# A change to a kernel

A Trainium2 kernel in raw Bass. Each change is traced through the code before it is run; then its result is given, and at the end why.

## The inputs

From the reference program:

~~~python
kernel_name = 'mk_dlrm_tower_d1_rec_r8_5bc315'
~~~

The reference program's inputs, by name, type and shape:

~~~text
r_dense_features: float32 [512, 128]
ids: int32 [512, 26]
tbl_0: float32 [12500, 128]
tbl_1: float32 [1000, 128]
tbl_2: float32 [1250, 128]
tbl_3: float32 [12500, 128]
tbl_4: float32 [125000, 128]
tbl_5: float32 [1250, 128]
tbl_6: float32 [12500, 128]
tbl_7: float32 [12500, 128]
tbl_8: float32 [1250, 128]
tbl_9: float32 [1000, 128]
tbl_10: float32 [1000, 128]
tbl_11: float32 [1000, 128]
tbl_12: float32 [1250, 128]
tbl_13: float32 [1250, 128]
tbl_14: float32 [1250, 128]
tbl_15: float32 [1000, 128]
tbl_16: float32 [1250, 128]
tbl_17: float32 [12500, 128]
tbl_18: float32 [1250, 128]
tbl_19: float32 [1250, 128]
tbl_20: float32 [1250, 128]
tbl_21: float32 [1000, 128]
tbl_22: float32 [1000, 128]
tbl_23: float32 [1250, 128]
tbl_24: float32 [1250, 128]
tbl_25: float32 [1000, 128]
W_top1: float32 [607, 512]
b_top1: float32 [512]
W_top2: float32 [512, 256]
b_top2: float32 [256]
W_top3: float32 [256, 1]
~~~

## The kernel

This version passes the check below.

~~~python
import concourse.bass as bass
from concourse import mybir
from contextlib import ExitStack
F32 = mybir.dt.float32
F32R = mybir.dt.float32r
I32 = mybir.dt.int32
ACT = mybir.ActivationFunctionType
ALU = mybir.AluOpType
P = 128
B = 512
TILES = B // P
ROWS = [12500, 1000, 1250, 12500, 125000, 1250, 12500, 12500, 1250, 1000, 1000, 1000, 1250,
        1250, 1250, 1000, 1250, 12500, 1250, 1250, 1250, 1000, 1000, 1250, 1250, 1000]
NTAB = len(ROWS)
NF = NTAB + 1
SLOTS = 32
ONE_HOT = [1, 9, 10, 11, 2, 15, 5, 21, 22, 25]
GATHERED = [f for f in range(NTAB) if f not in ONE_HOT]
KP = P
CHUNKS = [-(-ROWS[f] // P) for f in ONE_HOT]
MAXC = max(CHUNKS)
CHUNK0 = [sum(CHUNKS[:i]) for i in range(len(ONE_HOT) + 1)]
NOH, NG = len(ONE_HOT), len(GATHERED)
SLOT_FEATURE = [0] + [f + 1 for f in GATHERED] + [f + 1 for f in ONE_HOT]
GROUP, GROUPS_AHEAD = 4, 5
GROUPS = [list(range(a, min(a + GROUP, NG))) for a in range(0, NG, GROUP)]
NGR = len(GROUPS)
NG_COL = NF
QUADS = P // 32
Q = P // QUADS
CHUNK_Q = 8
NCH = Q // CHUNK_Q
FLAT_W = NF - 1
FLAT = NF * FLAT_W
BAND = 14
BAND_ROWS = NF
NBAND = BAND_ROWS * BAND
KT, KR = 3, 9 * BAND
ONE_AT = NBAND - BAND
assert KT * KR == NBAND and BAND_ROWS * NF - BAND < FLAT + BAND
def band_pair(n):
    if n >= ONE_AT:
        return (NF - 1, n - ONE_AT - 1) if n > ONE_AT else None
    row, e = divmod(n, BAND)
    return divmod(NF * (row + 1) - BAND + e, FLAT_W)
HALVES, HB = 2, B // 2
H1, H2 = 512, 256
N1, N2 = H1 // P, H2 // P
K1 = KT + 1
OH_RING, IDS_RING = 8, 4
WARM_UP = 9
def pair_rows_of_w1():
    rows, seen = [], set()
    for k in range(KT):
        for pair in [band_pair(n) for n in range(k * KR, (k + 1) * KR)] + [None] * (P - KR):
            row = None
            if pair and pair[0] != pair[1]:
                i, j = sorted(SLOT_FEATURE[s] for s in pair)
                if (i, j) not in seen:
                    seen.add((i, j))
                    row = P + i * NF - i * (i + 1) // 2 + (j - i - 1)
            rows.append(row)
    assert len(seen) == NF * (NF - 1) // 2
    return rows
BIAS_ROW = ONE_AT // KR * P + ONE_AT % KR
ACT_CHUNK = [(i, c) for i in range(NOH) for c in ((4, 8) if CHUNKS[i] > 8 else (5,))]
DVE_CHUNK = [(i, c) for i in range(NOH) for c in range(CHUNKS[i]) if (i, c) not in ACT_CHUNK]
def chunks_made(chunks, i):
    return len([k for k in chunks if k[0] <= i])
PIECES = [[(0, 4), (4, CHUNKS[0])]] + [[(0, c)] for c in CHUNKS[1:]]
def pieces_split(i, c=None):
    return sum(len(p) for p in PIECES[:i]) + len([p for p in PIECES[i] if c is None or p[0] <= c])
ALL_GROUPS = [(t, g) for t in range(TILES) for g in range(NGR)]
FIRST_TABLE = 1
EARLY = ALL_GROUPS[:NOH - FIRST_TABLE]
REST = {t: [(t, g) for g in range(NGR) if (t, g) not in EARLY] for t in range(TILES)}
AFTER_TABLES = [g for t in range(TILES) for g in REST[t]]
assert len(AFTER_TABLES) == 7
BESIDE_GRAM = {0: [None, None, AFTER_TABLES[0], None], 1: [None, AFTER_TABLES[1], None, None],
               2: [AFTER_TABLES[3], None, None, AFTER_TABLES[4]], 3: []}
AFTER_DENSE, AFTER_LAYER2, LAST_GROUPS = AFTER_TABLES[2:3], AFTER_TABLES[5:6], AFTER_TABLES[6:]
def looks(ks):
    return [("group", *k) for k in ks if k]
LOOK_ORDER = [("dense",)] + looks(EARLY) + looks(BESIDE_GRAM[0]) + looks(BESIDE_GRAM[1])
LOOK_ORDER += [("turn", 0)] + looks(AFTER_DENSE) + [("turn", 1)] + looks(BESIDE_GRAM[2])
LOOK_ORDER += [("layer2", 0, n) for n in range(N2)] + looks(AFTER_LAYER2) + [("turn", 2)] + looks(LAST_GROUPS)
LOOK_ORDER += [("turn", 3)] + [("layer2", 1, n) for n in range(N2)]
LOOK = {what: n for n, what in enumerate(LOOK_ORDER)}
assert FIRST_TABLE == 1 and all(("group", *k) in LOOK for k in ALL_GROUPS)
def look_on_act(what):
    return what[0] == "layer2" or (what[0] == "group" and what[2] % 2 == 1)
LOOK_ACT = [w for w in LOOK_ORDER if look_on_act(w)]
LOOK_DVE = [w for w in LOOK_ORDER if not look_on_act(w)]
LATE_ORDER = [("table", i) for i in range(NOH)]
for _h in range(HALVES):
    LATE_ORDER += [("layer1", _h, 0), ("layer1", _h, 1), ("layer3", _h)]
LATE = {what: n for n, what in enumerate(LATE_ORDER)}
def late_on_act(what):
    return what[0] == "table"
LATE_ACT = [w for w in LATE_ORDER if late_on_act(w)]
LATE_DVE = [w for w in LATE_ORDER if not late_on_act(w)]
ROWS_OUT = 3 * 32 + NF
def build(nc, dense, ids_rows, ids_bcast, tables, padded, w1, w2, b2, w3, out):
    with ExitStack() as ctx:
        def sb(name, shape, dt=F32):
            return ctx.enter_context(nc.sbuf_tensor(name, shape, dt))
        def sem(name):
            return ctx.enter_context(nc.semaphore(name))
        idx = sb("idx", [P, TILES, NTAB], I32)
        ids = sb("ids", [P, IDS_RING, B], I32)
        row0 = {c: sb(f"row_of_partition_{c}", [P, c]) for c in sorted(set(CHUNKS))}
        x_rows = sb("x_rows", [P, TILES, P])
        e_rows = sb("e_rows", [P, GROUPS_AHEAD, GROUP, P])
        table = sb("table", [P, 2, MAXC, P])
        table_hi = sb("table_hi", [P, 2, MAXC, P], F32R)
        table_lo = sb("table_lo", [P, 2, MAXC, P], F32R)
        onehot = sb("onehot", [P, OH_RING, B], F32R)
        distance = sb("distance", [P, 2, B])
        eT = sb("eT", [P, B, SLOTS])
        x_hi = sb("x_hi", [P, B], F32R)
        x_lo = sb("x_lo", [P, B], F32R)
        dots = sb("dots", [P, 2, NG_COL, Q])
        flip = sb("flip", [P, NG_COL, Q])
        flat = sb("flat", [P, NF - BAND + NF * (BAND_ROWS - 1)])
        band = sb("band", [P, 2, NBAND])
        pT_hi = sb("pT_hi", [P, KT, HB], F32R)
        pT_lo = sb("pT_lo", [P, KT, HB], F32R)
        w1_raw = sb("w1_raw", [P, K1 + 1, H1])
        w1_hi = sb("w1_hi", [P, K1, H1], F32R)
        w1_lo = table_lo[:, :, :, :].rearrange("p a c d -> p (a c d)")[:, 0:K1 * H1].rearrange(
            "p (k n) -> p k n", n=H1)
        w2_raw = sb("w2_raw", [P, N1, H2])
        w2_hi = sb("w2_hi", [P, N1, H2], F32R)
        w2_lo = onehot[:, 4:6, :].rearrange("p a (k n) -> p (a k) n", n=H2)
        w3_sb = sb("w3_sb", [P, N2])
        b2_sb = sb("b2_sb", [P, N2])
        h1_hi = onehot[:, 0:2, :].rearrange("p a (k b) -> p (a k) b", b=HB)
        h1_lo = onehot[:, 2:4, :].rearrange("p a (k b) -> p (a k) b", b=HB)
        h2 = sb("h2", [P, N2, HB])
        y = sb("y", [1, B])
        ident = sb("ident", [P, P])
        one_col = sb("one_col", [P, P])
        look = ctx.enter_context(nc.psum_tensor("look", [P, 2, B], F32))
        gram = ctx.enter_context(nc.psum_tensor("gram", [P, 2, CHUNK_Q, P], F32))
        late = ctx.enter_context(nc.psum_tensor("late", [P, 2, B], F32))
        idx_in = sem("idx_in")
        ids_in = [sem(f"ids_in{k}") for k in range(IDS_RING)]
        table0_in = [sem(f"table0_in{k}") for k in range(2)]
        table_in = [sem(f"table_in{k}") for k in range(2)]
        x_in = sem("x_in")
        w_in = sem("w_in")
        rows_in = [[sem(f"rows_in{t}_{g}") for g in range(NGR)] for t in range(TILES)]
        y_out = sem("y_out")
        ident_ready = sem("ident_ready")
        row0_ready = sem("row0_ready")
        pads_ready = sem("pads_ready")
        hi_ready = sem("hi_ready")
        lo_ready = sem("lo_ready")
        distance_ready = sem("distance_ready")
        dots_zero = sem("dots_zero")
        flip_ready = sem("flip_ready")
        flat_ready = sem("flat_ready")
        band_ready = sem("band_ready")
        band_one = sem("band_one")
        act_warm = sem("act_warm")
        onehot_act = sem("onehot_act")
        onehot_dve = sem("onehot_dve")
        onehot_used = sem("onehot_used")
        look_full = sem("look_full")
        look_act = sem("look_act")
        look_dve = sem("look_dve")
        x_hi_ready = sem("x_hi_ready")
        w_sum = sem("w_sum")
        w_hi = sem("w_hi")
        w_lo = sem("w_lo")
        gram_full = sem("gram_full")
        dots_act = sem("dots_act")
        dots_dve = sem("dots_dve")
        late_full = sem("late_full")
        late_act = sem("late_act")
        late_dve = sem("late_dve")
        pT_hi_ready = sem("pT_hi_ready")
        h1_hi_ready = sem("h1_hi_ready")
        block = ctx.enter_context(nc.Block())
        def wait_look_done(eng, what):
            if look_on_act(what):
                eng.wait_ge(look_act, LOOK_ACT.index(what) + 1)
            else:
                eng.wait_ge(look_dve, LOOK_DVE.index(what) + 1)
        def wait_look_full(eng, what):
            eng.wait_ge(look_full, LOOK[what] + 1)
        def wait_late_done(eng, what):
            if late_on_act(what):
                eng.wait_ge(late_act, LATE_ACT.index(what) + 1)
            else:
                eng.wait_ge(late_dve, LATE_DVE.index(what) + 1)
        def wait_late_full(eng, what):
            eng.wait_ge(late_full, LATE[what] + 1)
        def wait_onehot_free(eng, free):
            if free < 0:
                return
            k = max(a for a in range(NOH) if CHUNK0[a] <= free)
            if free == CHUNK0[k + 1] - 1:
                wait_late_full(eng, ("table", k))
            else:
                eng.wait_ge(onehot_used, free + 1 - k)
        @block.sync
        def _(sp):
            def load_table(i):
                c = CHUNKS[i]
                if i >= 2:
                    sp.wait_ge(lo_ready, pieces_split(i - 2))
                sp.dma_start(table[0:KP, i % 2, 0:c, :],
                             padded[i].rearrange("(p c) d -> p c d", c=c)).then_inc(table_in[i % 2], 16)
            def load_ids(i):
                if i >= IDS_RING:
                    sp.wait_ge(onehot_dve, chunks_made(DVE_CHUNK, i - IDS_RING))
                    sp.wait_ge(onehot_act, chunks_made(ACT_CHUNK, i - IDS_RING))
                sp.dma_start(ids[:, i % IDS_RING, :], ids_bcast[ONE_HOT[i]:ONE_HOT[i] + 1, :].to_broadcast([P, B])
                             ).then_inc(ids_in[i % IDS_RING], 16)
            load_ids(0)
            for k, (a, c) in enumerate(PIECES[0]):
                sp.dma_start(table[0:KP, 0, a:c, :], padded[0].rearrange(
                    "(p c) d -> p c d", c=CHUNKS[0])[:, a:c, :]).then_inc(table0_in[k], 16)
            load_ids(1)
            load_table(1)
            sp.dma_start(x_rows[:, :, :], dense.rearrange("(t p) d -> p t d", p=P)).then_inc(x_in, 16)
            load_ids(2)
            load_ids(3)
            for i in range(2, NOH):
                load_table(i)
                if i + 2 < NOH:
                    load_ids(i + 2)
                if i == NOH - 1:
                    sp.dma_start(w1_raw[:, :, :], w1).then_inc(w_in, 16)
                    sp.dma_start(w2_raw[:, :, :], w2).then_inc(w_in, 16)
                    sp.dma_start(b2_sb[:, :], b2).then_inc(w_in, 16)
                    sp.dma_start(w3_sb[:, :], w3).then_inc(w_in, 16)
            wait_late_done(sp, ("layer3", HALVES - 1))
            sp.dma_start(out, y[:, :]).then_inc(y_out, 16)
            sp.wait_ge(y_out, 16)
        @block.gpsimd
        def _(pool):
            for c in sorted(row0):
                pool.iota(row0[c][:, :], pattern=[[1, c]], base=0, channel_multiplier=c,
                          allow_small_or_imprecise_dtypes=True).then_inc(row0_ready, 1)
            pool.memset(one_col[:, :], 1.0).then_inc(ident_ready, 1)
            pool.wait_ge(ident_ready, 1)
            pool.affine_select(out=ident[:, :], in_=one_col[:, :], compare_op=ALU.is_equal, fill=0.0,
                               base=0, pattern=[[-1, P]], channel_multiplier=1).then_inc(ident_ready, 1)
            pool.wait_ge(idx_in, 16)
            for t, g in ALL_GROUPS:
                n = t * NGR + g
                if n >= GROUPS_AHEAD:
                    wait_look_full(pool, ("group", *ALL_GROUPS[n - GROUPS_AHEAD]))
                for s in GROUPS[g]:
                    f = GATHERED[s]
                    pool.indirect_dma_start(
                        out=e_rows[:, n % GROUPS_AHEAD, s % GROUP, :], out_offset=None, in_=tables[f][:, :],
                        in_offset=bass.IndirectOffsetOnAxis(ap=idx[:, t, f:f + 1], axis=0)
                    ).then_inc(rows_in[t][g], 16)
        eT_flat = eT[:, :, :].rearrange("d b s -> d (b s)")
        @block.tensor
        def _(pe):
            def look_bank(what):
                n = LOOK[what]
                if n >= 2:
                    wait_look_done(pe, LOOK_ORDER[n - 2])
                return look[:, n % 2, :]
            def late_bank(what):
                n = LATE[what]
                if n >= 2:
                    wait_late_done(pe, LATE_ORDER[n - 2])
                return late[:, n % 2, :]
            def turn_dense():
                pe.wait_ge(ident_ready, 2)
                pe.wait_ge(x_in, 16)
                bank = look_bank(("dense",))
                for t in range(TILES):
                    last = pe.transpose(bank[:, t * P:(t + 1) * P], x_rows[:, t, :], ident[:, :])
                last.then_inc(look_full, 1)
            def one_hot_product(i):
                bank = late_bank(("table", i))
                for c in range(CHUNKS[i]):
                    if c in [a for a, _ in PIECES[i]]:
                        pe.wait_ge(hi_ready, pieces_split(i, c))
                        pe.wait_ge(lo_ready, pieces_split(i, c))
                    if (i, c) in ACT_CHUNK:
                        pe.wait_ge(onehot_act, ACT_CHUNK.index((i, c)) + 1)
                    else:
                        pe.wait_ge(onehot_dve, DVE_CHUNK.index((i, c)) + 1)
                    hot = onehot[0:KP, (CHUNK0[i] + c) % OH_RING, :]
                    pe.matmul(bank, table_hi[0:KP, i % 2, c, :], hot, start=c == 0, stop=False)
                    last = pe.matmul(bank, table_lo[0:KP, i % 2, c, :], hot, start=False, stop=c == CHUNKS[i] - 1)
                    if c < CHUNKS[i] - 1:
                        last.then_inc(onehot_used, 1)
                last.then_inc(late_full, 1)
            def turn_group(t, g):
                bank = look_bank(("group", t, g))
                pe.wait_ge(rows_in[t][g], 16 * len(GROUPS[g]))
                for k, s in enumerate(GROUPS[g]):
                    last = pe.transpose(bank[:, k * P:(k + 1) * P], e_rows[:, (t * NGR + g) % GROUPS_AHEAD, k, :], ident[:, :])
                last.then_inc(look_full, 1)
            def gram_tile(t):
                upto = LOOK["group", t, NGR - 1]
                if t == 0:
                    wait_late_done(pe, ("table", NOH - 1))
                    pe.wait_ge(pads_ready, 1)
                pe.wait_ge(look_act, len([w for w in LOOK_ACT if LOOK[w] <= upto]))
                pe.wait_ge(look_dve, len([w for w in LOOK_DVE if LOOK[w] <= upto]))
                for c in range(NCH):
                    n = t * NCH + c
                    if n >= 2:
                        pe.wait_ge(dots_act, n - 1)
                        pe.wait_ge(dots_dve, n - 1)
                    for q in range(CHUNK_Q):
                        b = t * P + (c * CHUNK_Q + q) * QUADS
                        last = pe.matmul(gram[0:ROWS_OUT, n % 2, q, 0:QUADS * NG_COL],
                                         eT_flat[:, b * SLOTS:b * SLOTS + ROWS_OUT],
                                         eT[:, b:b + QUADS, 0:NG_COL], start=True, stop=True)
                    last.then_inc(gram_full, 1)
                    if c < len(BESIDE_GRAM[t]) and BESIDE_GRAM[t][c]:
                        turn_group(*BESIDE_GRAM[t][c])
            def turn_pairs(t):
                bank = look_bank(("turn", t))
                pe.wait_ge(band_ready, 2 * (t + 1))
                for k in range(KT):
                    last = pe.transpose(bank[0:KR, k * P:(k + 1) * P], band[:, t % 2, k * KR:(k + 1) * KR], ident[:, :])
                last.then_inc(look_full, 1)
            def layer1_out(bank, n):
                return bank[:, (n % 2) * HB:(n % 2 + 1) * HB]
            def layer1_dense(h):
                if h == 0:
                    pe.wait_ge(w_hi, K1)
                    pe.wait_ge(w_lo, K1)
                cols = slice(h * HB, (h + 1) * HB)
                for i in range(2):
                    bank = late_bank(("layer1", h, i))
                    for n in (2 * i, 2 * i + 1):
                        o, rows = layer1_out(bank, n), slice(n * P, (n + 1) * P)
                        pe.matmul(o, w1_hi[:, KT, rows], x_hi[:, cols], start=n % 2 == 0, stop=False,
                                  skip_group_check=True)
                        pe.matmul(o, w1_lo[:, KT, rows], x_hi[:, cols], start=False, stop=False,
                                  skip_group_check=True)
                        pe.matmul(o, w1_hi[:, KT, rows], x_lo[:, cols], start=False, stop=False,
                                  skip_group_check=True)
            def layer1_pairs(h):
                def products(i, weights, pairs, last_of_bank):
                    bank = late[:, LATE["layer1", h, i] % 2, :]
                    for n in (2 * i, 2 * i + 1):
                        rows = slice(n * P, (n + 1) * P)
                        for k in range(KT):
                            for w in weights:
                                last = pe.matmul(layer1_out(bank, n), w[0:KR, k, rows], pairs[0:KR, k, :], start=False,
                                                 stop=last_of_bank and k == KT - 1, skip_group_check=True)
                    return last
                for i in range(2):
                    if i == 0:
                        pe.wait_ge(pT_hi_ready, 2 * (h + 1))
                    products(i, (w1_hi, w1_lo), pT_hi, False)
                    if i == 0:
                        wait_look_done(pe, ("turn", 2 * h + 1))
                    products(i, (w1_hi,), pT_lo, True).then_inc(late_full, 1)
            def layer2(h):
                if h == 0:
                    pe.wait_ge(w_hi, K1 + N1)
                    pe.wait_ge(w_lo, K1 + N1)
                banks = [look_bank(("layer2", h, n)) for n in range(N2)]
                def step(n, k):
                    o = banks[n][:, 0:HB]
                    rows = slice(n * P, (n + 1) * P)
                    pe.matmul(o, w2_hi[:, k, rows], h1_hi[:, k, :], start=k == 0, stop=False)
                    pe.matmul(o, w2_hi[:, k, rows], h1_lo[:, k, :], start=False, stop=False)
                    return pe.matmul(o, w2_lo[:, k, rows], h1_hi[:, k, :], start=False, stop=k == N1 - 1)
                wait_late_done(pe, ("layer1", h, 0))
                for n in range(N2):
                    for k in (0, 1):
                        step(n, k)
                wait_late_done(pe, ("layer1", h, 1))
                for n in range(N2):
                    for k in (2, 3):
                        last = step(n, k)
                    last.then_inc(look_full, 1)
            def layer3(h):
                bank = late_bank(("layer3", h))
                for k in range(N2):
                    wait_look_done(pe, ("layer2", h, k))
                    last = pe.matmul(bank[0:1, 0:HB], w3_sb[:, k:k + 1], h2[:, k, :], start=k == 0, stop=k == N2 - 1)
                last.then_inc(late_full, 1)
            def groups(ks):
                for k in ks:
                    turn_group(*k)
            pe.wait_ge(ident_ready, 2)
            for _ in range(WARM_UP):
                pe.matmul(gram[:, 0, 0, :], ident[:, :], ident[:, :], start=True, stop=True)
            for i in range(NOH):
                one_hot_product(i)
                if i >= FIRST_TABLE:
                    turn_group(*EARLY[i - FIRST_TABLE])
                else:
                    turn_dense()
            gram_tile(0)
            gram_tile(1)
            turn_pairs(0)
            layer1_dense(0)
            groups(AFTER_DENSE)
            turn_pairs(1)
            layer1_pairs(0)
            gram_tile(2)
            layer2(0)
            groups(AFTER_LAYER2)
            turn_pairs(2)
            layer3(0)
            layer1_dense(1)
            groups(LAST_GROUPS)
            gram_tile(3)
            turn_pairs(3)
            layer1_pairs(1)
            layer2(1)
            layer3(1)
        def group_copy(eng, copy, t, g, done):
            what = ("group", t, g)
            n = len(GROUPS[g])
            wait_look_full(eng, what)
            s = 1 + GROUPS[g][0]
            copy(eT[:, t * P:(t + 1) * P, s:s + n],
                 look[:, LOOK[what] % 2, 0:n * P].rearrange("d (f b) -> d b f", f=n)).then_inc(done, 1)
        def dots_copy(copy, t, c, j):
            n = t * NCH + c
            rows = slice(32 * j, min(32 * j + 32, ROWS_OUT))
            q0 = c * CHUNK_Q
            return copy(dots[rows, t % 2, :, q0:q0 + CHUNK_Q],
                        gram[rows, n % 2, :, j * NG_COL:(j + 1) * NG_COL].rearrange("f q g -> f g q"))
        def turned(t):
            cols = slice(t % 2 * P, (t % 2 + 1) * P)
            src = look[0:KR, LOOK["turn", t] % 2, 0:KT * P].rearrange("p (k j q) -> p k j q", k=KT, j=QUADS)
            return [src] + [x[0:KR, :, cols].rearrange("p k (q j) -> p k j q", j=QUADS) for x in (pT_hi, pT_lo)]
        def w_piece(k):
            if k < K1:
                return w1_raw[:, k, :], w1_hi[:, k, :], w1_lo[:, k, :]
            return w2_raw[:, k - K1, :], w2_hi[:, k - K1, :], w2_lo[:, k - K1, :]
        @block.scalar
        def _(act):
            def copy(dst, src):
                return act.activation(dst, src, ACT.Copy)
            def split_hi(i):
                if i >= 2:
                    wait_late_full(act, ("table", i - 2))
                for k, (a, c) in enumerate(PIECES[i]):
                    if i == 0:
                        act.wait_ge(table0_in[k], 16)
                    else:
                        act.wait_ge(table_in[i % 2], 16 * (i // 2 + i % 2))
                    copy(table_hi[0:KP, i % 2, a:c, :], table[0:KP, i % 2, a:c, :]).then_inc(hi_ready, 1)
            def one_hot(i, c):
                n = ACT_CHUNK.index((i, c))
                free = CHUNK0[i] + c - OH_RING
                act.activation(distance[0:KP, n % 2, :], ids[0:KP, i % IDS_RING, :], ACT.Abs,
                               bias=row0[CHUNKS[i]][0:KP, c:c + 1], scale=-1.0).then_inc(distance_ready, 1)
                wait_onehot_free(act, free)
                act.wait_ge(distance_ready, n + 1)
                act.activation(onehot[0:KP, (free + OH_RING) % OH_RING, :], distance[0:KP, n % 2, :], ACT.Relu,
                               bias=1.0, scale=-1.0).then_inc(onehot_act, 1)
            def table_copy(i):
                wait_late_full(act, ("table", i))
                copy(eT[:, :, 1 + NG + i], late[:, LATE["table", i] % 2, :]).then_inc(late_act, 1)
            act.dma_start(idx[:, :, :], ids_rows).then_inc(idx_in, 16)
            act.wait_ge(band_one, 1)
            copy(distance[0:1, 0, 0:1], band[0:1, 0, ONE_AT:ONE_AT + 1]).then_inc(act_warm, 1)
            act.wait_ge(row0_ready, len(row0))
            split_hi(0)
            def groups(ks):
                for k in ks:
                    if look_on_act(("group", *k)):
                        group_copy(act, copy, *k, look_act)
            def one_hots(i):
                act.wait_ge(ids_in[i % IDS_RING], 16 * (i // IDS_RING + 1))
                for a, c in ACT_CHUNK:
                    if a == i:
                        one_hot(i, c)
            act.wait_ge(act_warm, 1)
            one_hots(0)
            for i in range(NOH):
                if i + 1 < NOH:
                    split_hi(i + 1)
                if i == 1:
                    wait_look_full(act, ("dense",))
                    bank = look[:, LOOK["dense",] % 2, :]
                    copy(eT[:, :, 0], bank)
                    copy(x_hi[:, :], bank).then_inc(x_hi_ready, 1)
                if i >= 1:
                    table_copy(i - 1)
                if i - 1 >= FIRST_TABLE:
                    groups([EARLY[i - 1 - FIRST_TABLE]])
                if i + 1 < NOH:
                    one_hots(i + 1)
            table_copy(NOH - 1)
            groups(EARLY[-1:])
            act.wait_ge(w_in, 16 * 4)
            act.wait_ge(w_sum, 1)
            def dots_tile(t):
                if t >= 2:
                    act.wait_ge(flip_ready, t - 1)
                for c in range(NCH):
                    act.wait_ge(gram_full, t * NCH + c + 1)
                    dots_copy(copy, t, c, 0)
                    dots_copy(copy, t, c, 1).then_inc(dots_act, 1)
                    groups([k for k in BESIDE_GRAM[t][c:c + 1] if k])
                    if t < 2:
                        raw, hi, _ = w_piece(t * NCH + c)
                        copy(hi, raw).then_inc(w_hi, 1)
            def turn_hi(t):
                if t == 2:
                    wait_late_full(act, ("layer1", 0, 1))
                wait_look_full(act, ("turn", t))
                src, hi, _ = turned(t)
                copy(hi, src).then_inc(pT_hi_ready, 1)
            def h1_split(h):
                if h:
                    wait_look_full(act, ("layer2", h - 1, N2 - 1))
                for i in range(2):
                    wait_late_full(act, ("layer1", h, i))
                    act.activation(h1_hi[:, 2 * i:2 * i + 2, :], late[:, LATE["layer1", h, i] % 2, :].rearrange(
                        "n (k b) -> n k b", k=2), ACT.Relu).then_inc(h1_hi_ready, 1)
            def h2_relu(h):
                if h:
                    wait_late_full(act, ("layer3", h - 1))
                for n in range(N2):
                    wait_look_full(act, ("layer2", h, n))
                    act.activation(h2[:, n, :], look[:, LOOK["layer2", h, n] % 2, 0:HB],
                                   ACT.Relu, bias=b2_sb[:, n:n + 1]).then_inc(look_act, 1)
            dots_tile(0)
            dots_tile(1)
            turn_hi(0)
            groups(AFTER_DENSE)
            turn_hi(1)
            h1_split(0)
            dots_tile(2)
            h2_relu(0)
            groups(AFTER_LAYER2)
            turn_hi(2)
            groups(LAST_GROUPS)
            dots_tile(3)
            turn_hi(3)
            h1_split(1)
            h2_relu(1)
        @block.vector
        def _(dve):
            copy = dve.tensor_copy
            def split_lo(i):
                for a, c in PIECES[i]:
                    dve.wait_ge(hi_ready, pieces_split(i, a))
                    dve.tensor_tensor(table_lo[0:KP, i % 2, a:c, :], table[0:KP, i % 2, a:c, :],
                                      table_hi[0:KP, i % 2, a:c, :].bitcast(F32), ALU.subtract
                                      ).then_inc(lo_ready, 1)
            def one_hot(i, c):
                n = CHUNK0[i] + c
                wait_onehot_free(dve, n - OH_RING)
                dve.tensor_scalar(onehot[0:KP, n % OH_RING, :], ids[0:KP, i % IDS_RING, :],
                                  row0[CHUNKS[i]][0:KP, c:c + 1], None, ALU.is_equal).then_inc(onehot_dve, 1)
            dve.memset(band[:, :, ONE_AT:ONE_AT + 1], 1.0).then_inc(band_one, 1)
            dve.memset(eT[:, :, NF:SLOTS], 0.0).then_inc(pads_ready, 1)
            dve.wait_ge(row0_ready, len(row0))
            def groups(ks):
                for k in ks:
                    if not look_on_act(("group", *k)):
                        group_copy(dve, copy, *k, look_dve)
            def one_hots(i, mine):
                for c in mine:
                    one_hot(i, c)
            mine = [c for a, c in DVE_CHUNK if a == 0]
            dve.wait_ge(ids_in[0], 16)
            one_hots(0, mine[:2])
            split_lo(0)
            one_hots(0, mine[2:])
            for i in range(NOH):
                if i + 1 < NOH:
                    split_lo(i + 1)
                    dve.wait_ge(ids_in[(i + 1) % IDS_RING], 16 * ((i + 1) // IDS_RING + 1))
                    one_hots(i + 1, [c for a, c in DVE_CHUNK if a == i + 1])
                if i == 1:
                    dve.wait_ge(x_hi_ready, 1)
                    dve.tensor_tensor(x_lo[:, :], look[:, LOOK["dense",] % 2, :], x_hi[:, :].bitcast(F32),
                                      ALU.subtract).then_inc(look_dve, 1)
                if i == 2:
                    dve.memset(dots[3 * 32:, :, :, :], 0.0).then_inc(dots_zero, 1)
                if i - 1 >= FIRST_TABLE:
                    groups([EARLY[i - 1 - FIRST_TABLE]])
            dve.wait_ge(w_in, 16 * 4)
            dve.tensor_tensor(w1_raw[:, KT, :], w1_raw[:, KT, :], w1_raw[:, KT + 1, :], ALU.add
                              ).then_inc(w_sum, 1)
            groups(EARLY[-1:])
            def dots_tile(t):
                if t == 0:
                    dve.wait_ge(dots_zero, 1)
                for c in range(NCH):
                    dve.wait_ge(gram_full, t * NCH + c + 1)
                    dots_copy(copy, t, c, 2)
                    dots_copy(copy, t, c, 3).then_inc(dots_dve, 1)
                    groups([k for k in BESIDE_GRAM[t][c:c + 1] if k])
                    if t < 2:
                        raw, hi, lo = w_piece(t * NCH + c)
                        dve.wait_ge(w_hi, t * NCH + c + 1)
                        dve.tensor_tensor(lo, raw, hi.bitcast(F32), ALU.subtract).then_inc(w_lo, 1)
            def flip_tile(t):
                if t >= 2:
                    wait_look_full(dve, ("turn", t - 2))
                dve.wait_ge(dots_act, (t + 1) * NCH)
                dve.wait_ge(dots_dve, (t + 1) * NCH)
                dve.transpose(flip[:, :, :], dots[:, t % 2, :, :]).then_inc(flip_ready, 1)
                dve.wait_ge(flip_ready, t + 1)
                copy(flat[:, 0:FLAT].rearrange("p (g f) -> p g f", f=FLAT_W), flip[:, :, 0:FLAT_W]).then_inc(flat_ready, 1)
                copy(band[:, t % 2, ONE_AT + 1:], flip[:, NF - 1, 0:BAND - 1]).then_inc(band_ready, 1)
                dve.wait_ge(flat_ready, t + 1)
                copy(band[:, t % 2, 0:ONE_AT].rearrange("p (g e) -> p g e", e=BAND),
                     flat[:, NF - BAND:].rearrange("p (g e) -> p g e", e=NF)[:, :, 0:BAND]).then_inc(band_ready, 1)
            def turn_lo(t):
                dve.wait_ge(pT_hi_ready, t + 1)
                src, hi, lo = turned(t)
                dve.tensor_tensor(lo, src, hi.bitcast(F32), ALU.subtract).then_inc(look_dve, 1)
            def h1_rest(h):
                for i in range(2):
                    dve.wait_ge(h1_hi_ready, 2 * h + i + 1)
                    rows = slice(2 * i, 2 * i + 2)
                    dve.scalar_tensor_tensor(out=h1_lo[:, rows, :],
                                             in0=late[:, LATE["layer1", h, i] % 2, :].rearrange(
                                                 "n (k b) -> n k b", k=2),
                                             scalar=0.0, in1=h1_hi[:, rows, :].bitcast(F32),
                                             op0=ALU.max, op1=ALU.subtract).then_inc(late_dve, 1)
            def y_copy(h):
                wait_late_full(dve, ("layer3", h))
                copy(y[0:1, h * HB:(h + 1) * HB], late[0:1, LATE["layer3", h] % 2, 0:HB]).then_inc(late_dve, 1)
            dots_tile(0)
            flip_tile(0)
            dots_tile(1)
            flip_tile(1)
            turn_lo(0)
            groups(AFTER_DENSE)
            turn_lo(1)
            h1_rest(0)
            dots_tile(2)
            flip_tile(2)
            groups(AFTER_LAYER2)
            turn_lo(2)
            y_copy(0)
            groups(LAST_GROUPS)
            dots_tile(3)
            flip_tile(3)
            turn_lo(3)
            h1_rest(1)
            y_copy(1)
def kernel(**inputs):
    import numpy as np
    import concourse.bacc as bacc
    from concourse.bass_utils import run_bass_kernel_spmd
    ids = np.ascontiguousarray(inputs["ids"])
    w1 = np.ascontiguousarray(inputs["W_top1"])
    npairs = NF * (NF - 1) // 2
    w1_rows = np.zeros(((K1 + 1) * P, H1), w1.dtype)
    w1_rows[BIAS_ROW] = inputs["b_top1"]
    for n, r in enumerate(pair_rows_of_w1()):
        if r is not None:
            w1_rows[n] = w1[r]
    w1_rows[KT * P:K1 * P] = w1[0:P]
    w1_rows[K1 * P:] = w1[P + npairs:]
    arrays = {
        "dense": np.ascontiguousarray(inputs["r_dense_features"]),
        "ids_rows": np.ascontiguousarray(ids.reshape(TILES, P, NTAB).transpose(1, 0, 2)),
        "ids_bcast": np.ascontiguousarray(ids.T),
        "w1": np.ascontiguousarray(w1_rows.reshape(K1 + 1, P, H1).transpose(1, 0, 2)),
        "w2": np.ascontiguousarray(np.asarray(inputs["W_top2"]).reshape(N1, P, H2).transpose(1, 0, 2)),
        "b2": np.ascontiguousarray(np.asarray(inputs["b_top2"]).reshape(N2, P).T),
        "w3": np.ascontiguousarray(np.asarray(inputs["W_top3"]).reshape(N2, P).T),
    }
    for f in GATHERED:
        arrays[f"tbl_{f}"] = np.ascontiguousarray(inputs[f"tbl_{f}"])
    for f, c in zip(ONE_HOT, CHUNKS):
        rows = np.asarray(inputs[f"tbl_{f}"])
        arrays[f"tbl_{f}"] = np.zeros((P * c, P), rows.dtype)
        arrays[f"tbl_{f}"][:ROWS[f]] = rows
    nc = bacc.Bacc("TRN2", target_bir_lowering=False, num_devices=1)
    ap = {name: nc.dram_tensor(f"in_{name}", a.shape, mybir.dt.from_np(a.dtype), kind="ExternalInput").ap()
          for name, a in arrays.items()}
    out = nc.dram_tensor("out_y", (1, B), F32, kind="ExternalOutput").ap()
    build(nc, ap["dense"], ap["ids_rows"], ap["ids_bcast"], {f: ap[f"tbl_{f}"] for f in GATHERED},
          [ap[f"tbl_{f}"] for f in ONE_HOT], ap["w1"], ap["w2"], ap["b2"], ap["w3"], out)
    r = run_bass_kernel_spmd(nc, [{f"in_{name}": a for name, a in arrays.items()}], core_ids=[0])
    return r.results[0]["out_y"].reshape(B, 1)
~~~

## The check

Each version is built for the chip and then run in the instruction-level simulator with its race detector on. The run must end, and the outputs must be finite and agree with the reference within bounds. A version can fail by a data race, a semaphore race, a deadlock, NaN or inf, wrong values, a read of memory that it has not written, or a refusal by the build. The simulator fills memory that was never written with NaN and refuses most reads of bytes that still belong to an earlier tile. The race detector takes semaphore waits and drains, with what follows from them, as order. Queue order serves between TensorE's matmuls and transposes, except in the row-tile case below; on another engine it does not order a compute instruction's write after an earlier compute instruction's read, whatever the distance. It also counts as data races, when nothing orders them, two engines on one PSUM bank and 32-partition quadrant, reads included; two matmuls from different row tiles of one tiling mode into one bank and quadrant; and two Pool instructions in which different Q7 cores both read or both write the same 16 partitions, the cores being counted from each operand's start partition. A wait on an engine's compute instruction covers its earlier compute instructions. Most reads of SBUF or PSUM bytes last written under another tensor's name are refused, padding included.

## Change 1, to the kernel above

~~~diff
--- before.py
+++ after.py
@@ -67,7 +67,7 @@
 DVE_CHUNK = [(i, c) for i in range(NOH) for c in range(CHUNKS[i]) if (i, c) not in ACT_CHUNK]
 def chunks_made(chunks, i):
     return len([k for k in chunks if k[0] <= i])
-PIECES = [[(0, 4), (4, CHUNKS[0])]] + [[(0, c)] for c in CHUNKS[1:]]
+PIECES = [[(0, 2), (2, CHUNKS[0])]] + [[(0, c)] for c in CHUNKS[1:]]
 def pieces_split(i, c=None):
     return sum(len(p) for p in PIECES[:i]) + len([p for p in PIECES[i] if c is None or p[0] <= c])
 ALL_GROUPS = [(t, g) for t in range(TILES) for g in range(NGR)]
@@ -78,17 +78,20 @@
 assert len(AFTER_TABLES) == 7
 BESIDE_GRAM = {0: [None, None, AFTER_TABLES[0], None], 1: [None, AFTER_TABLES[1], None, None],
                2: [AFTER_TABLES[3], None, None, AFTER_TABLES[4]], 3: []}
-AFTER_DENSE, AFTER_LAYER2, LAST_GROUPS = AFTER_TABLES[2:3], AFTER_TABLES[5:6], AFTER_TABLES[6:]
+AFTER_DENSE, LAST_GROUPS = AFTER_TABLES[2:3], AFTER_TABLES[5:]
+TURN2_AFTER = 1
 def looks(ks):
     return [("group", *k) for k in ks if k]
 LOOK_ORDER = [("dense",)] + looks(EARLY) + looks(BESIDE_GRAM[0]) + looks(BESIDE_GRAM[1])
 LOOK_ORDER += [("turn", 0)] + looks(AFTER_DENSE) + [("turn", 1)] + looks(BESIDE_GRAM[2])
-LOOK_ORDER += [("layer2", 0, n) for n in range(N2)] + looks(AFTER_LAYER2) + [("turn", 2)] + looks(LAST_GROUPS)
+LOOK_ORDER += looks(LAST_GROUPS) + [("turn", 2)] + [("layer2", 0, n) for n in range(N2)]
 LOOK_ORDER += [("turn", 3)] + [("layer2", 1, n) for n in range(N2)]
 LOOK = {what: n for n, what in enumerate(LOOK_ORDER)}
 assert FIRST_TABLE == 1 and all(("group", *k) in LOOK for k in ALL_GROUPS)
 def look_on_act(what):
-    return what[0] == "layer2" or (what[0] == "group" and what[2] % 2 == 1)
+    if what[0] == "group":
+        return what[1:] in EARLY or what[2] % 2 == 1
+    return what[0] == "layer2"
 LOOK_ACT = [w for w in LOOK_ORDER if look_on_act(w)]
 LOOK_DVE = [w for w in LOOK_ORDER if not look_on_act(w)]
 LATE_ORDER = [("table", i) for i in range(NOH)]
@@ -96,7 +99,7 @@
     LATE_ORDER += [("layer1", _h, 0), ("layer1", _h, 1), ("layer3", _h)]
 LATE = {what: n for n, what in enumerate(LATE_ORDER)}
 def late_on_act(what):
-    return what[0] == "table"
+    return what[0] == "table" or what == ("layer3", 0)
 LATE_ACT = [w for w in LATE_ORDER if late_on_act(w)]
 LATE_DVE = [w for w in LATE_ORDER if not late_on_act(w)]
 ROWS_OUT = 3 * 32 + NF
@@ -248,6 +251,7 @@
             pool.wait_ge(ident_ready, 1)
             pool.affine_select(out=ident[:, :], in_=one_col[:, :], compare_op=ALU.is_equal, fill=0.0,
                                base=0, pattern=[[-1, P]], channel_multiplier=1).then_inc(ident_ready, 1)
+            pool.memset(dots[3 * 32:, :, :, :], 0.0).then_inc(dots_zero, 1)
             pool.wait_ge(idx_in, 16)
             for t, g in ALL_GROUPS:
                 n = t * NGR + g
@@ -321,6 +325,8 @@
                     last.then_inc(gram_full, 1)
                     if c < len(BESIDE_GRAM[t]) and BESIDE_GRAM[t][c]:
                         turn_group(*BESIDE_GRAM[t][c])
+                    if (t, c) == (3, TURN2_AFTER):
+                        turn_pairs(2)
             def turn_pairs(t):
                 bank = look_bank(("turn", t))
                 pe.wait_ge(band_ready, 2 * (t + 1))
@@ -407,13 +413,11 @@
             turn_pairs(1)
             layer1_pairs(0)
             gram_tile(2)
+            groups(LAST_GROUPS)
+            gram_tile(3)
             layer2(0)
-            groups(AFTER_LAYER2)
-            turn_pairs(2)
             layer3(0)
             layer1_dense(1)
-            groups(LAST_GROUPS)
-            gram_tile(3)
             turn_pairs(3)
             layer1_pairs(1)
             layer2(1)
@@ -506,6 +510,8 @@
                     dots_copy(copy, t, c, 0)
                     dots_copy(copy, t, c, 1).then_inc(dots_act, 1)
                     groups([k for k in BESIDE_GRAM[t][c:c + 1] if k])
+                    if (t, c) == (3, TURN2_AFTER):
+                        turn_hi(2)
                     if t < 2:
                         raw, hi, _ = w_piece(t * NCH + c)
                         copy(hi, raw).then_inc(w_hi, 1)
@@ -536,19 +542,19 @@
             turn_hi(1)
             h1_split(0)
             dots_tile(2)
-            h2_relu(0)
-            groups(AFTER_LAYER2)
-            turn_hi(2)
             groups(LAST_GROUPS)
             dots_tile(3)
+            h2_relu(0)
+            wait_late_full(act, ("layer3", 0))
+            copy(y[0:1, 0:HB], late[0:1, LATE["layer3", 0] % 2, 0:HB]).then_inc(late_act, 1)
             turn_hi(3)
             h1_split(1)
             h2_relu(1)
         @block.vector
         def _(dve):
             copy = dve.tensor_copy
-            def split_lo(i):
-                for a, c in PIECES[i]:
+            def split_lo(i, pieces):
+                for a, c in pieces:
                     dve.wait_ge(hi_ready, pieces_split(i, a))
                     dve.tensor_tensor(table_lo[0:KP, i % 2, a:c, :], table[0:KP, i % 2, a:c, :],
                                       table_hi[0:KP, i % 2, a:c, :].bitcast(F32), ALU.subtract
@@ -571,19 +577,19 @@
             mine = [c for a, c in DVE_CHUNK if a == 0]
             dve.wait_ge(ids_in[0], 16)
             one_hots(0, mine[:2])
-            split_lo(0)
-            one_hots(0, mine[2:])
+            split_lo(0, PIECES[0][:1])
+            one_hots(0, mine[2:4])
+            split_lo(0, PIECES[0][1:])
+            one_hots(0, mine[4:])
             for i in range(NOH):
                 if i + 1 < NOH:
-                    split_lo(i + 1)
+                    split_lo(i + 1, PIECES[i + 1])
                     dve.wait_ge(ids_in[(i + 1) % IDS_RING], 16 * ((i + 1) // IDS_RING + 1))
                     one_hots(i + 1, [c for a, c in DVE_CHUNK if a == i + 1])
                 if i == 1:
                     dve.wait_ge(x_hi_ready, 1)
                     dve.tensor_tensor(x_lo[:, :], look[:, LOOK["dense",] % 2, :], x_hi[:, :].bitcast(F32),
                                       ALU.subtract).then_inc(look_dve, 1)
-                if i == 2:
-                    dve.memset(dots[3 * 32:, :, :, :], 0.0).then_inc(dots_zero, 1)
                 if i - 1 >= FIRST_TABLE:
                     groups([EARLY[i - 1 - FIRST_TABLE]])
             dve.wait_ge(w_in, 16 * 4)
@@ -598,6 +604,8 @@
                     dots_copy(copy, t, c, 2)
                     dots_copy(copy, t, c, 3).then_inc(dots_dve, 1)
                     groups([k for k in BESIDE_GRAM[t][c:c + 1] if k])
+                    if (t, c) == (3, TURN2_AFTER):
+                        turn_lo(2)
                     if t < 2:
                         raw, hi, lo = w_piece(t * NCH + c)
                         dve.wait_ge(w_hi, t * NCH + c + 1)
@@ -640,9 +648,6 @@
             h1_rest(0)
             dots_tile(2)
             flip_tile(2)
-            groups(AFTER_LAYER2)
-            turn_lo(2)
-            y_copy(0)
             groups(LAST_GROUPS)
             dots_tile(3)
             flip_tile(3)
~~~

### Trace

**Step 1. Hunks.**
- `PIECES[0]` becomes (0,2),(2,8): `table0_in`, `hi_ready`, `lo_ready`.
- `LAST_GROUPS` takes two groups, `TURN2_AFTER = 1`, `LOOK_ORDER` is reordered, and all `EARLY` groups go to ACT: `look` banks, `look_act`, `look_dve`.
- `("layer3", 0)` is evacuated by ACT: `late_act`, `late_dve`, `y`.
- The `dots[96:]` memset moves to Pool: `dots_zero`.
- PE: `turn_pairs(2)` moves inside `gram_tile(3)`, and `gram_tile(3)` comes before `layer2(0)`.
- ACT: `turn_hi(2)` moves inside `dots_tile(3)`; `h2_relu(0)` and the y copy follow it.
- DVE: `split_lo` goes by piece, the memset is removed, `turn_lo(2)` moves inside `dots_tile(3)`, `y_copy(0)` is removed.

**Step 2. Constants.** NG = 16, NGR = 4. `EARLY` holds 9 groups: (0,0)..(1,3) and (2,0). `AFTER_TABLES` is (2,1),(2,2),(2,3),(3,0),(3,1),(3,2),(3,3), seven as asserted.

New LOOK indices: dense 0, EARLY 1–9, (2,1) 10, (2,2) 11, turn0 12, (2,3) 13, turn1 14, (3,0) 15, (3,1) 16, (3,2) 17, (3,3) 18, turn2 19, layer2(0,·) 20–21, turn3 22, layer2(1,·) 23–24. PE increments `look_full` in this order.

`LOOK_DVE` is dense, (2,2), turn0, turn1, (3,0), (3,2), turn2, turn3. DVE increments `look_dve` in that order. ACT gives EARLY, (2,1), (2,3), (3,1), (3,3), then the layer2 entries, matching `LOOK_ACT`.

**Step 3. Pieces.** `pieces_split(0,0)` = 1, `pieces_split(0,2)` = 2, and later tables are unchanged. `mine` = 0,1,2,3,4,6,7. DVE makes one-hots 0,1, then lo piece 0, one-hots 2,3, lo piece 1, one-hots 4,6,7. These use slots below `OH_RING`, so no wait on PE arises. PE waits for `lo_ready` ≥ 2 at c = 2, and DVE reaches that after `hi_ready` ≥ 2 alone. No cycle.

**Step 4. All early groups on ACT.** PE at step i runs `turn_group(EARLY[i-1])`, LOOK i, and waits for LOOK i−2.
- i = 2 needs the dense entry on DVE (`x_lo`, DVE iteration 1). DVE first makes the one-hots of table 2, which need PE progress only within table 2's product, before that turn. `x_hi_ready` comes in ACT iteration 1.
- i ≥ 3 needs `EARLY[i-3]`, copied in ACT iteration i−1. That iteration first waits on table i−2 and on LOOK i−2 being full, both already issued by PE. `one_hots(i)` comes after the copy.

The dense bank 0 is reused at LOOK 2 behind `look_dve` ≥ 1, which follows `x_hi_ready` and so ACT's reads.

**Step 5. `gram_tile` waits.** For t = 0, upto = 4: `look_act` ≥ 4, `look_dve` ≥ 1, and `wait_late_done(("table", 9))`. ACT's `table_copy(9)` covers its earlier copies. For t = 1, upto = 8; for t = 2, upto = 13; for t = 3, upto = 18. All eT slots of each tile are covered.

**Step 6. Does `w1_lo`, aliasing `table_lo`, lose an order?** DVE writes it after `gram_full` ≥ 1, which follows the table matmuls in TensorE queue order. Closed.

**Step 7. Pool memset.** `dots[3 * 32:]` is SBUF, partitions 96–127, a legal Pool target. Its neighbours are `affine_select` on `ident` and the indirect DMAs, none touching `dots`. DVE keeps `dve.wait_ge(dots_zero, 1)` at t == 0 before writing rows 96–122. ACT writes rows 0–63 only. The transpose in `flip_tile` comes after DVE's wait. The removed DVE block carried no wait.

**Step 8. Deadlock around `gram_tile(3)`?** PE runs chunks n = 12, 13, then `turn_pairs(2)`. That waits on LOOK 17 ((3,2), DVE, `groups(LAST_GROUPS)`) and on `band_ready` ≥ 6 from `flip_tile(2)`. Both precede DVE's `dots_tile(3)`.

ACT copies chunk 13 and runs `turn_hi(2)`, waiting on layer1(0,1) and on `look_full` ≥ 20. DVE runs `turn_lo(2)` after `pT_hi_ready` ≥ 3. PE chunk 14 needs `dots_*` ≥ 13 and chunk 15 needs ≥ 14, given before those turns. `layer2(0)` waits on LOOK 18 and 19, then `h1_rest(0)`, all reachable.

**Step 9. Buffers around `turn(2)`.** The pT columns 0–127 were read by `layer1_pairs(0)`. `wait_late_full(act, ("layer1", 0, 1))` orders ACT's write, and DVE's follows through `pT_hi_ready`. Bank 1 (LOOK 19) was last read by DVE at 17 and by ACT at none since 13, and 15's claim waited for 13. ACT and DVE read bank 1 in sequence through `pT_hi_ready`. `turn_pairs(3)`, LOOK 22, waits for layer2(0,0) done on ACT.

**Step 10. `dots` slot 1 in tile 3.** ACT waits for `flip_ready` ≥ 2. DVE waited for `flip_ready` itself in `flip_tile(1)`. `flat` and `flip` are rewritten on DVE in tile 3. Is DVE's earlier read of `flip` and `flat` in `flip_tile(2)` ordered before that write? `flip_tile(3)` waits on turn 1 and on `dots_dve` ≥ 16, an increment from a later DVE instruction. A wait on a compute instruction covers that engine's earlier compute instructions, so the reads are ordered. `band` slot 1 is covered by the turn 1 wait.

**Step 11. `late` banks.** LATE: layer1(0,0) 10, (0,1) 11, layer3(0) 12, layer1(1,0) 13, (1,1) 14, layer3(1) 15. `LATE_ACT` is the ten tables plus layer3(0), count 11. `LATE_DVE` is 10, 11, 13, 14, 15, and DVE increments five times.

layer3(0) claims bank 0 after entry 10 on DVE. ACT's copy waits on `late_full` ≥ 13. `layer1_dense(1)` at i = 0 waits on entry 11, and at i = 1 (bank 0) on `late_act` ≥ 11. ACT writing fp32 `y` from PSUM is legal.

**Step 12. `y` and the store.** SP waits on `late_dve` ≥ 5 only. Is ACT's write of `y[0:1, 0:HB]` covered? The chain is: ACT copy → `late_act` 11 → PE wait in `layer1_dense(1)` → later `late_full` for layer3(1) → DVE `y_copy(1)` → `late_dve` 5 → SP. Ordered.

**Step 13. h1 and h2.** `h1_split(1)` waits for layer2(0,1) full. `h1_rest(1)` follows via `h1_hi_ready`. `h2_relu(1)` waits on layer3(0). `layer2(1)` claims LOOK 23 after 21 and LOOK 24 after turn3 on DVE.

**Step 14. `e_rows` ring.** Pool's gather n waits for group n−5 full. PE turns the groups in n order, so n = 14 and 15 need groups 9 and 10, long done. The gathers for n = 14 and 15 land behind `rows_in` waits.

**Step 15. Weighing.** No count mismatch, cycle or unordered access turned up. The riskiest new accesses are ACT's write of `y`, ordered to the store through `wait_late_done(pe, LATE_ORDER[n - 2])` in `layer1_dense(1)`, and the mid-gram pT write, closed by `wait_late_full(act, ("layer1", 0, 1))`. The forecast is a pass.

Verdict before the run: it passes the check (chance of passing: 85 in 100).

### Result

The version failed with a data race.

~~~text
RaceCondition: Serialization hazard (Pool instruction with Q7 core 6 writing SBUF partitions 96-111 then Pool instruction with Q7 core 0 writing SBUF partitions 96-111): the earlier instruction is Pool instruction #9 and engine Pool is only synchronized with Pool instructions through #8 when the current instruction issues; two Q7 cores both reading, or both writing, the same 16 SBUF partitions at the same time can corrupt data and hang the Pool engine (seen on trn2 hardware). Make the Pool engine wait for the earlier instruction's completion before it issues the current one.
Earlier instruction:
I-107 :  PL TensorScalarAffineSelect wait:S[ident_ready]>=1 out=[dt.float32@ident_set:[[128, 128], [1, 128]]] in=[R[Pool_zero], dt.float32@one_col_set:[[128, 128], [1, 128]]] base=0 pattern=[[-1, 128]] channel_multiplier=1 compare_op=AluOpType.is_equal fill_value=nan  update:S[ident_ready]++1
Current instruction:
I-108 :  PL Memset out=[dt.float32@dots_set+165888:[[1728, 32], [1, 1728]]] mode=Const constant=0  update:S[dots_zero]++1
~~~

## Trying a fix

The message names Pool's affine_select, I-107, in which core 6 writes partitions 96-111, and the following memset, I-108, in which core 0 writes them. Cores are counted from the operand's start partition: ident starts at 0, so 96-111 is core 6's share, while dots[3 * 32:] starts at 96, so core 0 takes it. The only wait between the one_col memset and these two is ident_ready >= 1, which covers Pool only through #8; affine_select is #9. The moved line pool.memset(dots[3 * 32:, :, :, :], 0.0) set this off, and step 7 compared tensors but not cores. A repair can make Pool wait for affine_select, whose own increment makes ident_ready 2. Waiting directly before the memset keeps it on Pool. The other Pool compute writes all start at partition 0.

~~~diff
--- before.py
+++ after.py
@@ -252,4 +252,5 @@
             pool.affine_select(out=ident[:, :], in_=one_col[:, :], compare_op=ALU.is_equal, fill=0.0,
                                base=0, pattern=[[-1, P]], channel_multiplier=1).then_inc(ident_ready, 1)
+            pool.wait_ge(ident_ready, 2)
             pool.memset(dots[3 * 32:, :, :, :], 0.0).then_inc(dots_zero, 1)
             pool.wait_ge(idx_in, 16)
~~~

With ident_ready >= 2, affine_select and the Pool instructions before it are complete when the dots memset issues, so no two cores write partitions 96-111 together. The semaphore reaches exactly 2 from earlier Pool instructions, so no deadlock arises and no count changes. The gathers after it are DMAs, and the memset reads nothing. The remaining risk is a fault hidden later, in the reordered turn(2), layer2(0) or y copy; recounting their banks and semaphores finds none. Chance of passing: 90 in 100.

The patched version passed the check.

The pass confirms that affine_select's completion was the missing order and that no reordered part hid a second fault the check can see; the patched version was not run on a chip. The patch cures the fault with a real wait. It keeps the whole change, the memset on Pool included, and gives up only the overlap between these two Pool instructions. No other printed place needs mending.

## Why change 1 failed

The check's rule goes by partitions and Q7 cores, whatever the tensors. Before the change, DVE did this memset, and only indirect DMAs followed `affine_select` on Pool, so queue order between Pool compute writes with different starts was never relied on. The Trainium skill, "GPSIMD Engine Reference", agrees that consecutive Pool instructions are no barrier between cores; the message reports corruption and hangs on trn2.

The trace in hindsight. Step 7 went wrong: "Its neighbours are `affine_select` on `ident` and the indirect DMAs, none touching `dots`." It took different tensors to mean no conflict and never compared partitions or cores. Step 15 then left the memset out of its riskiest accesses.

Step 4 has a smaller slip: table 2's one-hots are numbers 16–23 and wait for slots freed by 8–15, so they need table 1's product, not table 2's. Its finding of no cycle holds. The deciding steps on the reordered work, 8 to 12, hold on recount, and the patched version passed with that work unchanged.

To carry over. When a change adds or moves a Pool compute instruction, compare its operands with those of the other Pool compute instructions, adjacent or not, that no wait separates from it. Where two operands start at different partitions, map both operands' partitions to Q7 cores from their start partitions. If different cores both write or both read the same 16 partitions, look for a wait on Pool that covers the earlier instruction's completion, even when the tensors differ.
